# Vector-engine weight path for part of the last unit, re-homed setup buffers, and a task scheduler without its tuning tables

A Trainium2 kernel in Tile, reviewed for correctness before it was run.

## The reference

~~~python
import numpy as np
import jax
import jax.numpy as jnp
def _softmax(x, axis=-1):
    return jax.nn.softmax(x, axis=axis)
def _gelu(x):
    return jax.nn.gelu(x, approximate=True)
def _silu(x):
    return jax.nn.silu(x)
def _sigmoid(x):
    return jax.nn.sigmoid(x)
def _layernorm(x, axis=-1, eps=1e-5):
    m = jnp.mean(x, axis=axis, keepdims=True)
    v = jnp.var(x, axis=axis, keepdims=True)
    return (x - m) / jnp.sqrt(v + eps)
def _scatter_add(tgt, idx, src, axis=0):
    return tgt.at[idx].add(src)
def _segment_sum(src, seg, n):
    return jax.ops.segment_sum(src, seg, n)
kernel_name = 'mk_adj_preln_d1_adj_64_b566e2'
def setup_inputs(seed: int = 0):
    np.random.seed(seed)
    _w = jnp.asarray
    def _rec_inputs():
        import jax
        import jax.numpy as jnp
        _gk = jax.random.key(seed)
        x = -9.806e-05 + 1 * jax.random.normal(jax.random.fold_in(_gk, 1), (4096, 64), jnp.float32)
        _w = (1.0 + jnp.arange(4096, dtype=jnp.float32)) ** -0.5
        _w = _w / _w.mean()
        _pij = jnp.clip(0.00390625 * _w[:, None] * _w[None, :], 0.0, 1.0)
        _a = jax.random.uniform(jax.random.fold_in(_gk, 2), (4096, 4096)) < _pij
        _af = _a.astype(jnp.float32)
        adj = _af
        return x, adj
    x, adj = _rec_inputs()
    def _L0_gnn_setup():
        import jax, jax.numpy as jnp
        import numpy as np
        N, D_IN, D_OUT = (8192, 64, 64)
        MAX_NEIGH = 100
        DECAY = 0.5
        key = jax.random.key(seed)
        k1, k2, k3, k4 = jax.random.split(key, 4)
        stdv = 1.0 / np.sqrt(D_OUT)
        inputs = {'input': jax.random.normal(k1, (N, D_IN), dtype=jnp.float32), 'adj': jax.random.randint(k2, (N, N), 0, 2).astype(jnp.float32), 'weight': jax.random.uniform(k3, (D_IN, D_OUT), minval=-stdv, maxval=stdv, dtype=jnp.float32), 'bias': jax.random.uniform(k4, (D_OUT,), minval=-stdv, maxval=stdv, dtype=jnp.float32)}
        return inputs
    _L0_gnn_all = _L0_gnn_setup()
    _L0_gnn_in = {k: v for k, v in _L0_gnn_all.items() if k in ('weight', 'bias', )}
    del _L0_gnn_all
    return {
        "x": x,
        "adj": adj,
        "L0_gnn_weight": _L0_gnn_in["weight"],
        "L0_gnn_bias": _L0_gnn_in["bias"],
    }
def reference(x, adj, L0_gnn_weight, L0_gnn_bias):
    import jax
    import jax.numpy as jnp
    def _L0_gnn_ref(input, adj, weight, bias):
        import jax, jax.numpy as jnp
        import numpy as np
        N, D_IN, D_OUT = (8192, 64, 64)
        MAX_NEIGH = 100
        DECAY = 0.5
        support = input @ weight
        mask = (adj != 0).astype(support.dtype)
        rank = jnp.cumsum(mask, axis=1)
        deg = rank[:, -1:]
        k = jnp.minimum(deg, float(MAX_NEIGH))
        pos = rank - (deg - k)
        w = mask * jnp.where(pos > 0, DECAY ** (k - pos), 0.0)
        out = w @ support + bias
        return out
    h = jnp.maximum(_layernorm(x, axis=-1), 0.0)
    x = x + _L0_gnn_ref(h, adj, L0_gnn_weight, L0_gnn_bias)
    return x
~~~

## The kernel before

This version passed the check below.

~~~python
from contextlib import ExitStack
import concourse.bass as bass
import concourse.tile as tile
from concourse import mybir
from concourse.masks import make_identity
from concourse._compat import with_exitstack
F32 = mybir.dt.float32
F32R = mybir.dt.float32r
BF16 = mybir.dt.bfloat16
F16 = mybir.dt.float16
I8 = mybir.dt.int8
I32 = mybir.dt.int32
U32 = mybir.dt.uint32
U8 = mybir.dt.uint8
AF = mybir.ActivationFunctionType
ALU = mybir.AluOpType
AX = mybir.AxisListType
PE_E, DVE_E, ACT_E, POOL_E = (nc_engine for nc_engine in (
    mybir.EngineType.PE, mybir.EngineType.DVE, mybir.EngineType.Activation, mybir.EngineType.Pool))
MAX_NEIGH = 100
EPS = 1e-5
OFF = 104
SUB = 32
UNIT = 2.0 ** -9
LN2 = 0.6931471805599453
@with_exitstack
def kernel_body(
    ctx: ExitStack,
    tc: tile.TileContext,
    x: bass.AP,
    adj: bass.AP,
    weight: bass.AP,
    bias: bass.AP,
    out: bass.AP,
):
    nc = tc.nc
    P = 128
    N, D = x.shape
    B = N // P
    E = 4
    H = 2
    HB = B // H
    CB = HB // E
    RT = N // P
    HT = RT // H
    TG = 4
    W = TG * P
    G = RT // TG
    UNITS = [(g, c * P * E, n) for g in range(G) for c, n in ((4, 4), (0, 4))]
    U = len(UNITS)
    UT = [(u, tt) for u in range(U) for tt in range(TG)]
    NT = len(UT)
    POS = [sum(UNITS[v][2] for v, _ in UT[:n]) // 2 for n in range(NT + 1)]
    NP = 2 * CB
    NA = 8
    NV = 5
    NB = 2
    const = ctx.enter_context(tc.tile_pool(name="const", bufs=1))
    setup = ctx.enter_context(tc.tile_pool(name="setup", bufs=1))
    apool = ctx.enter_context(tc.tile_pool(name="apool", bufs=NA))
    bpool = ctx.enter_context(tc.tile_pool(name="bpool", bufs=6))
    mpool = ctx.enter_context(tc.tile_pool(name="mpool", bufs=3))
    wpool = ctx.enter_context(tc.tile_pool(name="wpool", bufs=NP + 4))
    dpool = ctx.enter_context(tc.tile_pool(name="dpool", bufs=2))
    bhpool = ctx.enter_context(tc.tile_pool(name="bhpool", bufs=3))
    opool = ctx.enter_context(tc.tile_pool(name="opool", bufs=1))
    ps_t = ctx.enter_context(tc.tile_pool(name="ps_t", bufs=NB, space=bass.MemoryType.PSUM))
    ps_v = ctx.enter_context(tc.tile_pool(name="ps_v", bufs=NV, space=bass.MemoryType.PSUM))
    ps_a = ctx.enter_context(tc.tile_pool(name="ps_a", bufs=1, space=bass.MemoryType.PSUM))
    adj_v = adj.rearrange("(r p t) n -> p r t n", r=H, t=HT)
    out_v = out.rearrange("(r p t) d -> p r t d", r=H, t=HT)
    tiles = {}
    xt = apool.tile([P, N // H], F32, tag="a_sb", name="xt")
    xr = const.tile([P, H, HT, D], F32, name="xr")
    xr_v = x.rearrange("(r p t) d -> p r t d", r=H, t=HT)
    def load(n):
        u, tt = UT[n]
        g, c0, cb = UNITS[u]
        t = g * TG + tt
        tiles[n] = apool.tile([P, N // H], F32, tag="a_sb", name="a_sb")
        nc.sync.dma_start(tiles[n][:, :cb * E * P], adj_v[:, t // HT, t % HT, c0:c0 + cb * E * P])
    def fetch(r):
        nc.sync.dma_start(xr[:, r, :, :], xr_v[:, r, :, :])
    w2 = setup.tile([P, H, D], F32, name="w2")
    bias_sb = const.tile([P, 1], F32, name="bias_sb")
    def load_rest():
        nc.sync.dma_start(bias_sb[:D], bias.rearrange("(d o) -> d o", o=1))
    junk = setup.tile([P, W], BF16, name="junk")
    nc.vector.memset(junk, 0.0)
    nc.vector.memset(w2, 0.0)
    nc.vector.memset(bias_sb, 0.0)
    for h in range(H):
        nc.scalar.dma_start(w2[h * D:(h + 1) * D, h, :], weight)
    pi = setup.tile([P, 6], I32, name="pi")
    nc.gpsimd.iota(pi[:, 0:1], pattern=[[0, 1]], base=0, channel_multiplier=1)
    bits = setup.tile([P, 5], I32, name="bits")
    for i, b in enumerate((4, 96, 3, 31, 24)):
        nc.gpsimd.memset(bits[:, i:i + 1], b)
    thr, later, excess = {}, {}, {}
    for cb in sorted({cb for g, c0, cb in UNITS}):
        thr[cb] = setup.tile([P, 4, SUB], F32, name=f"thr{cb}")
        later[cb] = const.tile([P, 2, P], F16, name=f"later{cb}")
        excess[cb] = const.tile([P, 1], F32, name=f"excess{cb}")
        nc.gpsimd.memset(thr[cb], 4096.0)
        nc.gpsimd.iota(thr[cb][:, :, 4:4 + 4 * cb].rearrange("p j (a f c) -> p j a f c", f=2, c=4),
                       pattern=[[1, 4]] + [[32, 2]] * (cb == CB) + [[16, 2], [4, 4]], base=0, channel_multiplier=0,
                       allow_small_or_imprecise_dtypes=True)
        nc.gpsimd.memset(thr[cb][:, :, 0:1], -1.0)
    idx = setup.tile([P, 2, 4, SUB], F32, name="idx")
    nc.gpsimd.iota(idx, pattern=[[8, 2], [1, 4], [0, SUB]], base=4, channel_multiplier=0, allow_small_or_imprecise_dtypes=True)
    base = 257 * OFF + 1088 * (OFF - SUB + 1)
    fours = setup.tile([P, 2, 4], F32, name="fours")
    nc.gpsimd.iota(fours[:, 0, :], pattern=[[1, 4]], base=20, channel_multiplier=0, allow_small_or_imprecise_dtypes=True)
    for i, c in enumerate((1088 * UNIT, 2.0 ** 23 * UNIT, base * UNIT // 1, base * UNIT % 1)):
        nc.gpsimd.memset(fours[:, 1, i:i + 1], c)
    lane = setup.tile([P, 4, SUB], F32, name="lane")
    nc.gpsimd.iota(lane, pattern=[[0, 4], [1, SUB]], base=0, channel_multiplier=0, allow_small_or_imprecise_dtypes=True)
    ident = const.tile([P, P], F32, name="ident")
    make_identity(nc, ident)
    less = setup.tile([P, H, D], F32, name="less")
    nc.vector.memset(less, 0.0)
    ones = setup.tile([P, H], F32, name="ones")
    nc.vector.memset(ones, 0.0)
    for h in range(H):
        nc.vector.memset(ones[h * D:(h + 1) * D, h:h + 1], 1.0)
    for h in range(H):
        q = slice(h * D, (h + 1) * D)
        nc.vector.tensor_scalar(less[q, h, :], ident[q, q], -1.0 / D, None, op0=ALU.add)
    tri = const.tile([P, P], F16, name="tri")
    nc.gpsimd.memset(tri, 1.0)
    nc.gpsimd.affine_select(out=tri, in_=tri, compare_op=ALU.is_gt, fill=0.0, base=0,
                            pattern=[[-1, P]], channel_multiplier=1)
    nc.gpsimd.affine_select(out=tri.rearrange("p (b l) -> p b l", l=SUB), in_=tri.rearrange("p (b l) -> p b l", l=SUB),
                            compare_op=ALU.is_ge, fill=0.0, base=SUB - 1, pattern=[[SUB, 4], [0, SUB]], channel_multiplier=-1)
    nc.gpsimd.affine_select(out=tri, in_=tri, compare_op=ALU.not_equal, fill=-float(OFF), base=0,
                            pattern=[[-1, P]], channel_multiplier=1)
    band = const.tile([P, 2 * SUB - 4], F16, name="band")
    nc.gpsimd.memset(band, 0.0)
    for q in range(4):
        nc.gpsimd.memset(band[q * SUB:(q + 1) * SUB, SUB - 4 + q:SUB - 3 + q], 1.0)
    over = setup.tile([P, 1], F16, name="over")
    nc.gpsimd.memset(over, 136.0)
    floor = const.tile([P, 1], F32, name="floor")
    nc.gpsimd.memset(floor, -38.0 * LN2)
    pf = setup.tile([P, 6], F32, name="pf")
    row = pf[:, 4:5]
    where = const.tile([P, 2, P], F16, name="where")
    one = setup.tile([P, 1], F32, name="one")
    used = setup.tile([P, 2], F32, name="used")
    def order_of(cb):
        sub = setup.tile([P, 2], F32, name=f"sub{cb}")
        nc.vector.scalar_tensor_tensor(sub[:, 0:1], pf[:, 1:2], 8.0 if cb == CB else 2.0, pf[:, 3:4], op0=ALU.mult, op1=ALU.add)
        nc.vector.scalar_tensor_tensor(sub[:, 0:1], pf[:, 2:3], 0.125, sub[:, 0:1], op0=ALU.mult, op1=ALU.add)
        nc.vector.tensor_scalar(sub[:, 1:2], sub[:, 0:1], 16.0, None, op0=ALU.add)
        nc.vector.memset(sub[:1, 0:1], 4000.0)
        for f in range(2):
            nc.vector.tensor_scalar(later[cb][:, f, :], thr[cb].rearrange("p j r -> p (j r)"), sub[:, f:f + 1], used[:, f:f + 1],
                                    op0=ALU.is_lt, op1=ALU.mult)
    def constants(n):
        if n == 0:
            nc.vector.tensor_tensor(pi[:, 1:], pi[:, 0:1].to_broadcast([P, 5]), bits, op=ALU.bitwise_and)
            nc.vector.tensor_copy(pf, pi)
            nc.vector.tensor_scalar(used, pf[:, 5:6].to_broadcast([P, 2]), 8.0, None, op0=ALU.is_equal)
            nc.vector.memset(used[:1, 0:1], 1.0)
            nc.vector.tensor_scalar(one, row, 20.0, -1.0, op0=ALU.is_ge, op1=ALU.mult)
        elif n == 1:
            col = setup.tile([P, 5], F32, name="col")
            nc.vector.scalar_tensor_tensor(col[:, :4], fours[:, 0, :], row, fours[:, 1, :], op0=ALU.is_equal, op1=ALU.mult)
            nc.vector.reduce_sum(col[:, 4:5], col[:, 1:4], axis=AX.X)
            fixed = setup.tile([P, 4, SUB], F32, name="fixed")
            nc.vector.tensor_scalar(fixed, lane, col[:, 0:1], col[:, 4:5], op0=ALU.mult, op1=ALU.add)
            row4 = setup.tile([P, 1], F32, name="row4")
            nc.vector.tensor_scalar(row4, row, -4.0, None, op0=ALU.add)
            pick = setup.tile([P, 2, P], F32, name="pick")
            idx_v = idx.rearrange("p a j l -> p a (j l)")
            nc.vector.tensor_scalar(pick, idx_v, row, 2.0 ** -8, op0=ALU.is_equal, op1=ALU.mult)
            nc.vector.scalar_tensor_tensor(pick, idx_v, row4, pick, op0=ALU.is_equal, op1=ALU.add)
            nc.vector.scalar_tensor_tensor(where, pick, 256 * UNIT,
                                           fixed.rearrange("p j l -> p (j l)").unsqueeze(1).to_broadcast([P, 2, P]),
                                           op0=ALU.mult, op1=ALU.add)
    hr = const.tile([P, B, 2, D], F32R, name="hr")
    xs = setup.tile([P, B, D], F32, name="xs")
    sq = xs.rearrange("p (b s) d -> p b (s d)", s=2)
    rx = setup.tile([P, HB, P], F32, name="rx")
    none = ps_a.tile([P, W], F32, tag="acc", name="none")
    def warm(n):
        for i in range(n):
            nc.tensor.matmul(none, junk[:, :P], junk, start=True, stop=True)
    pxs, sqs, ns = {}, {}, {}
    def turn(h, t0):
        pv = pxs[h, t0] = ps_v.tile([P, P, 4], F32, tag="v", name="px")
        for t in range(4):
            nc.tensor.transpose(pv[:D, :, t], xr[:, h, t0 + t, :], ident)
    def turned(h, t0):
        to = xt.rearrange("d (p t) -> d p t", t=HT)[h * D:(h + 1) * D, :, t0:t0 + 4]
        nc.scalar.activation(to, pxs.pop((h, t0))[:D], AF.Copy)
    def center(n):
        pxs[n] = ps_v.tile([P, W], F32, tag="v", name="pc")
        nc.tensor.matmul(pxs[n], less.rearrange("p h d -> p (h d)"), xt[:, n * W:(n + 1) * W], start=True, stop=True)
    def groups(of, n):
        return of[:, 4 * n:4 * n + 4, :].rearrange("p j (c l) -> p c j l", l=SUB)
    def square(n):
        nc.scalar.activation(groups(sq, n), pxs[n].rearrange("p (c j l) -> p c j l", c=4, j=4), AF.Square, scale=D ** -0.5)
    def relu(n):
        nc.scalar.activation(groups(rx, n), pxs.pop(n).rearrange("p (c j l) -> p c j l", c=4, j=4), AF.Relu)
    def spread(n):
        if n == 0:
            pxs["var"] = ps_v.tile([P, W], F32, tag="v", name="pd")
        for b in range(4 * n, 4 * n + 4):
            nc.tensor.matmul(pxs["var"][:, H * b:H * (b + 1)], sq[:, b, :], ones, start=True, stop=True)
    def root():
        var, ns["y"], ns["t"] = (setup.tile([P, HB, H], F32, name=n) for n in ("var", "y", "t"))
        nc.vector.tensor_scalar(var, pxs.pop("var")[:, :HB * H].rearrange("p (b h) -> p b h", h=H), EPS, 2.0 ** -76, op0=ALU.add, op1=ALU.mult)
        nc.vector.tensor_scalar(ns["y"].bitcast(I32), var.bitcast(I32), 1, None, op0=ALU.logical_shift_right)
        nc.vector.tensor_scalar(ns["y"].bitcast(I32), ns["y"].bitcast(I32), -1.0, 1597463007.0, op0=ALU.mult, op1=ALU.add)
        ns["v"] = var
    def power():
        y, t, v = ns["y"], ns["t"], ns["v"]
        nc.gpsimd.tensor_scalar(v, v, -0.5, None, op0=ALU.mult)
        for i in range(3):
            nc.gpsimd.tensor_tensor(t, y, y, op=ALU.mult)
            nc.gpsimd.tensor_tensor(t, t, v, op=ALU.mult)
            nc.gpsimd.tensor_scalar(t, t, 1.5, None, op0=ALU.add)
            nc.gpsimd.tensor_tensor(y, y, t, op=ALU.mult)
    def support(n):
        pp = pxs["s", n] = ps_v.tile([P, 4, H, D], F32, tag="v", name="pp")
        for b in range(4):
            nc.tensor.matmul(pp[:, b, :, :], rx[:, 4 * n + b, :], w2.rearrange("p h d -> p (h d)"), start=True, stop=True)
    def scale(n):
        nc.vector.tensor_mul(xs.rearrange("p (h b) d -> p b h d", h=H)[:, 4 * n:4 * n + 4, :, :], pxs.pop(("s", n)),
                             ns["y"][:, 4 * n:4 * n + 4, :].unsqueeze(3).to_broadcast([P, 4, H, D]))
    def piece(h, i):
        return slice(h * HB + i * HB // 2, h * HB + (i + 1) * HB // 2)
    def first(h, i):
        nc.scalar.activation(hr[:, piece(h, i), 0, :], xs[:, piece(h, i), :], AF.Copy)
    def second(h, i):
        nc.vector.tensor_sub(hr[:, piece(h, i), 1, :], xs[:, piece(h, i), :], hr[:, piece(h, i), 0, :].bitcast(F32))
    def count(cb):
        r = SUB * cb
        px = pxs["count", cb] = ps_v.tile([P, W], F32, tag="v", name="pn")
        nc.tensor.matmul(px[:, :1], later[cb][:r, 1, :], over[:r], start=True, stop=True)
    def counted(cb):
        nc.vector.tensor_scalar(excess[cb], pxs.pop(("count", cb))[:, :1], one, None, op0=ALU.add)
    masks, words, wts, accs, tots, pts, sums8, behind, vs, signed = {}, {}, {}, {}, {}, {}, {}, {}, {}, (2, 3, 5, 6, 12)
    def convert(n):
        cb = UNITS[UT[n][0]][2]
        m8 = bpool.tile([P, CB * P, E], U8, name="m8")
        m_v, a_v = m8[:, :cb * P, :], tiles.pop(n)[:, :cb * P * E]
        if cb == CB:
            m_v, a_v = m_v.rearrange("p q e -> p e q"), a_v.rearrange("p (e q) -> p e q", e=E)
        else:
            m_v, a_v = m_v.rearrange("p q (a f) -> p a f q", f=2), a_v.rearrange("p (f a q) -> p a f q", f=2, a=2)
        if n in signed:
            nc.scalar.activation(m_v.bitcast(I8), a_v, AF.Sign)
        else:
            nc.vector.tensor_scalar(m_v, a_v, 0.0, 64.0, op0=ALU.not_equal, op1=ALU.add)
        words[n] = m8
    def transpose(n, c0, c1):
        u, tt = UT[n]
        if tt == 0 and c0 == 0:
            masks[u] = mpool.tile([P, CB, W, 2], F16, name="mt")
        if c0 == 0:
            pts[n] = ps_t.tile([P, CB, P], F32, tag="t", name="pt")
        m32 = words[n].rearrange("p q e -> p (q e)").bitcast(F32)
        for c in range(c0, c1):
            nc.tensor.transpose(pts[n][:, c, :], m32[:, c * P:(c + 1) * P], ident)
    def settle(n):
        u, tt = UT[n]
        cb = UNITS[u][2]
        mw = masks[u].rearrange("p c i e -> p c (i e)").bitcast(U32)[:, :cb, tt * P:(tt + 1) * P]
        pt = pts.pop(n).bitcast(U32)[:, :cb, :]
        words.pop(n)
        if n in signed:
            nc.vector.tensor_scalar(mw, pt, 0x01010101, 0x40404040, op0=ALU.bitwise_and, op1=ALU.bitwise_or)
        else:
            nc.vector.tensor_copy(mw, pt)
    def totals(u):
        tot = pts[u, "n"] = ps_t.tile([P, W], F32, tag="t", name="tot")
        for a in range(2):
            for c in range(UNITS[u][2]):
                nc.tensor.matmul(tot[SUB * c:SUB * (c + 1), :], band[:, SUB - 12 - 4 * a:2 * SUB - 12 - 4 * a],
                                 masks[u][:, c, :, a], start=(a == 0), stop=(a == 1), skip_group_check=True)
    def bytes_of(u, f):
        r = SUB * UNITS[u][2]
        if u not in sums8:
            sums8[u] = dpool.tile([P, 2, W], F16, name="sums8")
        return sums8[u][:r, f, :], pts[u, "n"][:r].bitcast(U8).rearrange("p (i f) -> p f i", f=4)[:, 1 + f, :]
    def split(u):
        nc.scalar.activation(*bytes_of(u, 0), AF.Copy)
    def divide(u):
        nc.vector.tensor_copy(*bytes_of(u, 1))
    def halved(u):
        pts.pop((u, "n"))
    def carry(u):
        nc.gpsimd.tensor_copy(sums8[u][:1, 0, :], behind[u - 1][:1, :])
    def suffix(u):
        cb = UNITS[u][2]
        r = SUB * cb
        sums = sums8.pop(u)
        px = pts[u, "s"] = ps_t.tile([P, W], F32, tag="t", name="ps")
        for f in range(2):
            nc.tensor.matmul(px, later[cb][:r, f, :], sums[:r, f, :], start=(f == 0), stop=(f == 1))
    def clamp(u):
        behind[u] = bhpool.tile([P, W], F16, name="behind")
        nc.vector.tensor_scalar(behind[u], pts.pop((u, "s")), excess[UNITS[u][2]], float(MAX_NEIGH), op0=ALU.subtract, op1=ALU.min)
    def place(u, a):
        for j in range(4):
            v = vs[u, 4 * a + j] = ps_v.tile([P, W], F32, tag="v", name="v")
            q = slice(SUB * j, SUB * (j + 1))
            nc.tensor.matmul(v, where[q, a, :], behind[u][q, :], start=True, stop=False, skip_group_check=True)
        for c in range(4):
            for j in range(4):
                q = slice(SUB * j, SUB * (j + 1))
                m = masks[u][q, c, :, a] if UNITS[u][2] == CB else masks[u][q, c % 2, :, c // 2]
                nc.tensor.matmul(vs[u, 4 * a + j][SUB * c:SUB * (c + 1), :], tri[q, q], m, start=False, stop=True,
                                 skip_group_check=True)
    def weigh(u, k):
        wts[u, k] = wpool.tile([P, 2, W], F32R, name="wk")
        nc.scalar.activation(wts[u, k], vs.pop((u, k)).bitcast(U8).rearrange("p (i f) -> p f i", f=4)[:, :2, :], AF.Exp, scale=-LN2, bias=floor)
    def block(u, k):
        return UNITS[u][1] // P + k // 4 * 8 + k % 4
    def aggregate(u, k):
        g, c0, cb = UNITS[u]
        if k == 0 and c0 + cb * E * P == N:
            accs[g] = ps_a.tile([P, W], F32, tag="acc", name="acc")
        wk = wts.pop((u, k))
        for s in range(2):
            nc.tensor.matmul(accs[g], hr[:, block(u, k) + 4 * s, :, :].rearrange("p s d -> p (s d)"), wk[:, s, :],
                             start=(k == s == 0 and c0 + cb * E * P == N), stop=(c0 == 0 and (k, s) == (2 * cb - 1, 1)))
    sums = {}
    def drain(g, part=None):
        w = W if part is None else W // 2
        sums[g, part] = opool.tile([P, w if part == 1 else W], F32, name="acc_part" if part == 1 else "acc_sb")
        r = slice((part or 0) * w, (part or 0) * w + w)
        if part == 1:
            nc.vector.tensor_scalar(sums[g, part], accs[g][:, r], bias_sb, None, op0=ALU.add)
        else:
            nc.scalar.activation(sums[g, part][:, :w], accs[g][:, r], AF.Identity, bias=bias_sb)
    def turn_back(g, part=None):
        if ("o", g) not in pts:
            pts["o", g] = ps_t.tile([P, TG, 2, D], F32, tag="t", name="po")
        n = TG if part is None else TG // 2
        for tt in range(n):
            nc.tensor.transpose(pts["o", g][:, (part or 0) * n + tt, :, :].rearrange("p s d -> p (s d)"),
                                sums[g, part][:, tt * P:(tt + 1) * P], ident)
    def finish(g, part=None):
        r = slice(0, TG) if part is None else slice(part * TG // 2, (part + 1) * TG // 2)
        t = slice(g * TG % HT + r.start, g * TG % HT + r.stop)
        o = xr[:, g * TG // HT, t, :]
        nc.vector.tensor_add(o, pts["o", g][:, r, 0, :], o)
        nc.vector.tensor_add(o, pts["o", g][:, r, 1, :], o)
        if part is not None:
            (nc.sync if part else nc.scalar).dma_start(out_v[:, g * TG // HT, t, :], o)
    def store(r):
        n = HT - TG if r else HT
        nc.sync.dma_start(out_v[:, r, :n, :], xr[:, r, :n, :])
    shift = {"aggregate": 56.5, "carry": -33, "center": -22.5, "clamp": -3, "constants": 17.5, "convert": 38.5, "drain": -32.5,
             "finish": -27, "first": -5.5, "order_of": -3, "place": 1, "power": -38.5, "relu": 13, "root": 21, "scale": 32.5,
             "second": 66, "settle": -19.5, "split": -26, "spread": -11.5, "square": 8.5, "suffix": 15.5, "support": 28.5,
             "totals": -2.5, "transpose": 1, "turn": 15, "turn_back": 55, "turned": 13.5, "weigh": 17.5}
    own = {
           "aggregate": {(0, 0): 6, (0, 1): 10, (0, 2): -1, (0, 4): -11, (0, 5): 21, (0, 6): -8, (0, 7): -1, (1, 0): -1, (1, 1): -1, (1, 3): 7, (1, 4): -8, (1, 5): -1},
           "carry": {(1,): -20}, "center": {(0,): 26, (1,): 62, (2,): 2, (3,): 1}, "clamp": {(0,): -2, (1,): 8, (2,): -1},
           "constants": {(0,): 5, (1,): -2},
           "convert": {(10,): -1, (11,): -16, (12,): -10, (13,): 12, (14,): -15, (15,): 12, (2,): 20, (3,): -8, (4,): -31, (7,): -6, (8,): -7, (9,): 2},
           "count": {(2,): 1, (4,): -10}, "counted": {(2,): -18, (4,): -19},
           "first": {(0, 0): -2, (0, 1): 19, (1, 0): -2, (1, 1): -9}, "order_of": {(2,): 4},
           "place": {(1, 0): 2, (1, 1): -8, (2, 0): 16}, "relu": {(0,): 24, (1,): 1, (3,): 2}, "root": {(): -17},
           "scale": {(1,): 12, (2,): 1, (3,): -5}, "second": {(0, 0): -2, (0, 1): -12, (1, 0): -5},
           "settle": {(0,): 5, (1,): -8, (10,): 5, (11,): 15, (12,): 4, (13,): 1, (14,): 21, (2,): -5, (3,): -8, (4,): 8, (5,): -4, (6,): -1, (7,): 24, (8,): 5, (9,): -2},
           "split": {(1,): 6, (2,): 2}, "spread": {(0,): -5, (1,): 1, (2,): 4, (3,): 1}, "square": {(0,): 2, (1,): 10, (2,): 4},
           "suffix": {(0,): -8, (1,): 20}, "support": {(0,): 5, (2,): -3, (3,): 8}, "totals": {(0,): 14, (1,): -8},
           "transpose": {(0, 2, 4): 4, (1, 0, 2): -3, (1, 2, 4): -6, (10, 0, 2): -7, (10, 2, 4): -6, (11, 0, 2): 16, (11, 2, 4): 5, (12, 0, 2): 8, (12, 2, 4): -5, (13, 0, 2): 8, (13, 2, 4): 4, (14, 0, 2): -1, (14, 2, 4): -8, (2, 0, 2): -11, (3, 0, 2): -2, (3, 2, 4): -4, (4, 0, 2): 26, (4, 2, 4): 19, (5, 0, 2): 6, (5, 2, 4): -3, (6, 0, 2): 4, (6, 2, 4): 14, (7, 0, 2): 14, (7, 2, 4): -1, (8, 0, 2): 4, (9, 2, 4): -6},
           "turn": {(0, 0): -2, (0, 12): 5, (0, 4): 5, (0, 8): 16, (1, 0): -10, (1, 12): -9, (1, 4): -8, (1, 8): 6},
           "turned": {(0, 12): 12, (0, 4): -4, (1, 0): 4, (1, 12): 16, (1, 8): 8},
           "weigh": {(0, 0): 11, (0, 1): -2, (0, 2): -4, (0, 3): -1, (0, 4): 8, (0, 6): 3, (0, 7): -1, (1, 0): -6, (1, 2): -18, (1, 3): 8, (1, 4): 4, (1, 6): -8}}
    tasks, kinds = {}, {}
    def task(f, args, engine, rank, hold, lag, needs, pool=None):
        kind = engine, f.__name__
        rank += shift.get(f.__name__, 0) + own.get(f.__name__, {}).get(args, 0)
        tasks[f.__name__, *args] = f, args, engine, rank, hold, lag, needs, pool
        kinds.setdefault(kind, []).append((f.__name__, *args))
    PE, DVE, ACT, POOL, SP = range(5)
    for r in range(H):
        task(fetch, (r,), SP, 0.5, 0, 0, [])
    for n in range(NT):
        slot = ("center", 3) if n == NA - 1 else ("convert", n - NA) if n >= NA else None
        task(load, (n,), SP, n, 0, 0, [slot])
    task(load_rest, (), SP, NA, 0, 0, [("load", NA - 1)])
    for h in (0, 1):
        for t0 in range(0, HT, 4):
            task(turn, (h, t0), PE, -16, 430, 680, [("fetch", h)], ("v", ("turned", h, t0)))
            task(turned, (h, t0), ACT, -16, 480, 640, [("turn", h, t0)])
    for n in range(4):
        task(center, (n,), PE, -11, 860, 1060, [("turned", 1, HT - 4)], ("v", ("relu", n)))
        task(square, (n,), ACT, -16, 490, 640, [("center", n)])
        task(relu, (n,), ACT, -15, 490, 640, [("square", n)])
    supports = [2, 3, 0, 1] if UNITS[0][2] < CB else [0, 1, 2, 3]
    for n in range(4):
        task(spread, (n,), PE, -14, 850, 1050, [("square", n)], None if n else ("v", ("root",)))
    for i, n in enumerate(supports):
        task(support, (n,), PE, -3.5, 890, 1090, [("relu", n)], ("v", ("scale", n)))
        task(scale, (n,), DVE, -20 + 2 * i, 610, 730, [("support", n), ("power",)])
    task(root, (), DVE, -13, 480, 600, [("spread", 3)])
    task(power, (), POOL, -13, 2600, 2700, [("root",)])
    task(constants, (0,), DVE, -20, 800, 850, [])
    task(constants, (1,), DVE, -14, 1700, 1750, [])
    for cb in sorted({cb for g, c0, cb in UNITS}, key=lambda cb: cb != UNITS[0][2]):
        task(order_of, (cb,), DVE, -20, 1000, 1050, [("constants", 0)])
        task(count, (cb,), PE, -9, 120, 300, [("order_of", cb)], ("v", ("counted", cb)))
        task(counted, (cb,), DVE, -9, 160, 250, [("count", cb)])
    pieces = sorted(range(4), key=lambda i: next(u for u, (g, c0, cb) in enumerate(UNITS) if c0 // P <= 8 * i < c0 // P + 4 * cb))
    for n, i in enumerate(pieces):
        task(first, (i // 2, i % 2), ACT, 1 + 4 * n, 520, 650, [("scale", i % 2 * 2 + 1), ("support", supports[-1])])
        task(second, (i // 2, i % 2), DVE, -2 + 4 * n, 610, 740, [("first", i // 2, i % 2)])
    for n, (u, tt) in enumerate(UT):
        at, cb = POS[n], UNITS[u][2]
        full, on_act = cb == CB, n in signed
        task(convert, (n,), ACT if on_act else DVE, at - 17, (2370 if full else 1250) if on_act else 1280 if full else 680,
             (2550 if full else 1430) if on_act else 1450 if full else 850, [("load", n)], ("b", ("transpose", n, cb - 2, cb)))
        for c in range(0, cb, 2):
            task(transpose, (n, c, c + 2), PE, at - 13 + c // 2, 220, 450,
                 [("convert", n)] + ([("place", u - 3, UNITS[u - 3][2] // 2 - 1)] if u > 2 else []), None if c else ("t", ("settle", n)))
        task(settle, (n,), DVE, at - 18, 610 if full else 340, 730 if full else 460, [("transpose", n, cb - 2, cb)])
    for u, (g, c0, cb) in enumerate(UNITS):
        at, full, head = POS[u * TG], cb == CB, c0 + cb * E * P == N
        task(totals, (u,), PE, at - 3, 660 if full else 560, 880 if full else 780, [("settle", u * TG + tt) for tt in range(TG)], ("t", ("halved", u)))
        task(split, (u,), ACT, at - 2.5, 560, 690, [("totals", u)])
        task(divide, (u,), DVE, at - 2.5, 600, 720, [("totals", u)])
        task(halved, (u,), POOL, at - 40, 0, 0, [("split", u), ("divide", u)])
        if not head:
            task(carry, (u,), POOL, at - 2.5, 750, 850, [("split", u), ("clamp", u - 1)])
        task(suffix, (u,), PE, at - 3.5, 450, 670, [("split" if head else "carry", u), ("divide", u)], ("t", ("clamp", u)))
        task(clamp, (u,), DVE, at - 6, 640, 760, [("suffix", u), ("counted", cb)])
        for k in range(2 * cb):
            due = at + k
            if k % 4 == 0:
                task(place, (u, k // 4), PE, due, 800, 920, [("clamp", u), ("constants", 1)], ("v", *(("weigh", u, k + j) for j in range(4))))
            task(weigh, (u, k), ACT, due + 2.5, 1000, 1130, [("place", u, k // 4)], ("w", ("aggregate", u, k)))
            piece_of = block(u, k) // (HB // 2)
            task(aggregate, (u, k), PE, due + 14, 480, 720, [("weigh", u, k), ("second", piece_of // 2, piece_of % 2)] +
                 ([("drain", g - 1)] if g and head and k == 0 else []))
        if c0 == 0:
            at = POS[(u + 1) * TG]
            if u < U - 1:
                task(drain, (g,), ACT, at, 560, 620, [("aggregate", u, 2 * cb - 1)] + ([("turn_back", g - 1)] if g else []))
                task(turn_back, (g,), PE, at + 5, 440, 660, [("drain", g)], ("t", ("finish", g)))
                task(finish, (g,), DVE, at + 2, 820, 880, [("turn_back", g)])
            else:
                for part in range(2):
                    task(drain, (g, part), DVE if part else ACT, at, 300, 350, [("aggregate", u, 2 * cb - 1)])
                    task(turn_back, (g, part), PE, at + 5, 220, 440, [("drain", g, part)])
                    task(finish, (g, part), DVE, at + 5, 400, 460, [("turn_back", g, part)])
    for r in range(H):
        task(store, (r,), SP, 1000, 0, 0, [("finish", (r + 1) * G // H - 1 - r), ("load", NT - 1)])
    places = {"v": NV, "t": NB, "b": 6, "w": NP + 4}
    ready = {None: 0}
    free = [1200, 3400, 4000, 5500, 800]
    wait = 400, 250, 250, 60, 0
    landed, taken, order = 0, {p: [] for p in places}, []
    while kinds:
        heads = []
        for kind, keys in kinds.items():
            f, args, engine, rank, hold, lag, needs, pool = tasks[keys[0]]
            if pool:
                needs = needs + (taken[pool[0]] + list(pool[1:]))[:-places[pool[0]]][-len(pool) + 1:]
            if all(r in ready for r in needs):
                heads.append((max([free[engine]] + [ready[r] for r in needs]), rank, engine, kind))
        soon, _, engine, _ = min(heads)
        _, at, kind = min((rank, at, kind) for at, rank, e, kind in heads if e == engine and at <= soon + wait[engine])
        key = kinds[kind].pop(0)
        if not kinds[kind]:
            del kinds[kind]
        f, args, _, _, hold, lag, _, pool = tasks[key]
        if pool:
            taken[pool[0]] += pool[1:]
        if f in (load, fetch):
            lag = max(landed - at, 2450) + (1280 if f is fetch else 620 * UNITS[UT[args[0]][0]][2])
            lag += 1400 if key == ("load", 6) else 0
            landed = at + lag
        ready[key] = at + lag + 60
        free[engine] = at + hold
        order.append((at, len(order), f, args))
    end = 1200
    for at, _, f, args in sorted(order, key=lambda o: o[:2]):
        if f in (turn, spread, support, count, transpose, totals, suffix, place, aggregate):
            if end is not None and at - end > 700:
                warm(int(at - end) // 430)
            end = None if f is aggregate or end is None else at + tasks[f.__name__, *args][4]
        f(*args)
    last = {}
    for i in nc.cur_bb.bb.instructions:
        if i.engine in (PE_E, DVE_E, ACT_E, POOL_E):
            if i.engine in last:
                tc.add_manual_dep(i, last[i.engine], mybir.DependencyInfo(
                    mybir.DependencyClass.NoSync, mybir.DependencyReason.DATA), reason="program order")
            last[i.engine] = i.name
_INS = ['x', 'adj', 'L0_gnn_weight', 'L0_gnn_bias']
_OUTS = [((4096, 64), 'float32')]
def kernel(**inputs):
    import numpy as _np
    import concourse.bacc as _bacc
    import concourse.tile as _tile
    from concourse import mybir as _mybir
    from concourse.bass_utils import run_bass_kernel_spmd as _run
    nc = _bacc.Bacc("TRN2", target_bir_lowering=False, num_devices=1)
    arrays, args = {}, []
    for name in _INS:
        a = _np.ascontiguousarray(inputs[name])
        arrays[f"in_{name}_dram"] = a
        args.append(nc.dram_tensor(f"in_{name}_dram", a.shape, _mybir.dt.from_np(a.dtype), kind="ExternalInput").ap())
    for i, (shape, dtype) in enumerate(_OUTS):
        dt = _mybir.dt.from_np(_np.dtype(dtype))
        args.append(nc.dram_tensor(f"out_{i}_dram", shape, dt, kind="ExternalOutput").ap())
    with _tile.TileContext(nc) as tc:
        kernel_body(tc, *args)
    r = _run(nc, [arrays], core_ids=[0])
    got = tuple(r.results[0][f"out_{i}_dram"] for i in range(len(_OUTS)))
    return got[0]
~~~

## The change

The change shortens the tail and the start of the kernel. Two weight tiles of the last unit are built on VectorE by writing a float exponent as an integer (`encode`, then `cut`), with a copy of the matching support rows scaled by 2^-11 on GpSimd (`lower`), so ScalarE has fewer exponentials at the end. The transposed input `xt` moves into a mask slot and the variance sums move into the accumulator bank, so adjacency loads and the `v` banks are not held up by setup. The hand-tuned rank tables are dropped, only two conversions stay on ScalarE, and the look-ahead windows are reset.

~~~diff
--- before.py
+++ after.py
@@ -51,8 +51,9 @@
     UT = [(u, tt) for u in range(U) for tt in range(TG)]
     NT = len(UT)
     POS = [sum(UNITS[v][2] for v, _ in UT[:n]) // 2 for n in range(NT + 1)]
     NP = 2 * CB
+    QUICK = (U - 1, 0), (U - 1, 4)
     NA = 8
     NV = 5
     NB = 2
     const = ctx.enter_context(tc.tile_pool(name="const", bufs=1))
@@ -62,16 +63,17 @@
     mpool = ctx.enter_context(tc.tile_pool(name="mpool", bufs=3))
     wpool = ctx.enter_context(tc.tile_pool(name="wpool", bufs=NP + 4))
     dpool = ctx.enter_context(tc.tile_pool(name="dpool", bufs=2))
     bhpool = ctx.enter_context(tc.tile_pool(name="bhpool", bufs=3))
+    tpool = ctx.enter_context(tc.tile_pool(name="tpool", bufs=1))
     opool = ctx.enter_context(tc.tile_pool(name="opool", bufs=1))
     ps_t = ctx.enter_context(tc.tile_pool(name="ps_t", bufs=NB, space=bass.MemoryType.PSUM))
     ps_v = ctx.enter_context(tc.tile_pool(name="ps_v", bufs=NV, space=bass.MemoryType.PSUM))
     ps_a = ctx.enter_context(tc.tile_pool(name="ps_a", bufs=1, space=bass.MemoryType.PSUM))
     adj_v = adj.rearrange("(r p t) n -> p r t n", r=H, t=HT)
     out_v = out.rearrange("(r p t) d -> p r t d", r=H, t=HT)
     tiles = {}
-    xt = apool.tile([P, N // H], F32, tag="a_sb", name="xt")
+    xt = mpool.tile([P, CB, W, 2], F16, name="mt").rearrange("p c i e -> p (c i e)").bitcast(F32)
     xr = const.tile([P, H, HT, D], F32, name="xr")
     xr_v = x.rearrange("(r p t) d -> p r t d", r=H, t=HT)
     def load(n):
         u, tt = UT[n]
@@ -181,8 +183,9 @@
     hr = const.tile([P, B, 2, D], F32R, name="hr")
     xs = setup.tile([P, B, D], F32, name="xs")
     sq = xs.rearrange("p (b s) d -> p b (s d)", s=2)
     rx = setup.tile([P, HB, P], F32, name="rx")
+    low = {uk: const.tile([P, 2, 2, D], F32R, name=f"low{i}") for i, uk in enumerate(QUICK)}
     none = ps_a.tile([P, W], F32, tag="acc", name="none")
     def warm(n):
         for i in range(n):
             nc.tensor.matmul(none, junk[:, :P], junk, start=True, stop=True)
@@ -204,9 +207,9 @@
     def relu(n):
         nc.scalar.activation(groups(rx, n), pxs.pop(n).rearrange("p (c j l) -> p c j l", c=4, j=4), AF.Relu)
     def spread(n):
         if n == 0:
-            pxs["var"] = ps_v.tile([P, W], F32, tag="v", name="pd")
+            pxs["var"] = ps_a.tile([P, W], F32, tag="acc", name="pd")
         for b in range(4 * n, 4 * n + 4):
             nc.tensor.matmul(pxs["var"][:, H * b:H * (b + 1)], sq[:, b, :], ones, start=True, stop=True)
     def root():
         var, ns["y"], ns["t"] = (setup.tile([P, HB, H], F32, name=n) for n in ("var", "y", "t"))
@@ -240,9 +243,9 @@
         px = pxs["count", cb] = ps_v.tile([P, W], F32, tag="v", name="pn")
         nc.tensor.matmul(px[:, :1], later[cb][:r, 1, :], over[:r], start=True, stop=True)
     def counted(cb):
         nc.vector.tensor_scalar(excess[cb], pxs.pop(("count", cb))[:, :1], one, None, op0=ALU.add)
-    masks, words, wts, accs, tots, pts, sums8, behind, vs, signed = {}, {}, {}, {}, {}, {}, {}, {}, {}, (2, 3, 5, 6, 12)
+    codes, masks, words, wts, accs, tots, pts, sums8, behind, vs, signed = {}, {}, {}, {}, {}, {}, {}, {}, {}, {}, (4, 5)
     def convert(n):
         cb = UNITS[UT[n][0]][2]
         m8 = bpool.tile([P, CB * P, E], U8, name="m8")
         m_v, a_v = m8[:, :cb * P, :], tiles.pop(n)[:, :cb * P * E]
@@ -316,17 +319,28 @@
                                  skip_group_check=True)
     def weigh(u, k):
         wts[u, k] = wpool.tile([P, 2, W], F32R, name="wk")
         nc.scalar.activation(wts[u, k], vs.pop((u, k)).bitcast(U8).rearrange("p (i f) -> p f i", f=4)[:, :2, :], AF.Exp, scale=-LN2, bias=floor)
+    def encode(u, k):
+        codes[u, k] = tpool.tile([P, 2, W], I32, name="code")
+        nc.vector.tensor_scalar(codes[u, k], vs.pop((u, k)).bitcast(U8).rearrange("p (i f) -> p f i", f=4)[:, :2, :],
+                                -2.0 ** 23, 100 * 2.0 ** 23, op0=ALU.mult, op1=ALU.add)
+    def cut(u, k):
+        wts[u, k] = wpool.tile([P, 2, W], F32R, name="wk")
+        nc.vector.tensor_scalar(wts[u, k], codes.pop((u, k)).bitcast(F32), 0.0, None, op0=ALU.max)
+    def lower(u, k):
+        for s in range(2):
+            nc.gpsimd.tensor_scalar(low[u, k][:, s, :, :], hr[:, block(u, k) + 4 * s, :, :].bitcast(F32), 2.0 ** -11, None, op0=ALU.mult)
     def block(u, k):
         return UNITS[u][1] // P + k // 4 * 8 + k % 4
     def aggregate(u, k):
         g, c0, cb = UNITS[u]
         if k == 0 and c0 + cb * E * P == N:
             accs[g] = ps_a.tile([P, W], F32, tag="acc", name="acc")
         wk = wts.pop((u, k))
         for s in range(2):
-            nc.tensor.matmul(accs[g], hr[:, block(u, k) + 4 * s, :, :].rearrange("p s d -> p (s d)"), wk[:, s, :],
+            parts = low[u, k][:, s, :, :] if (u, k) in QUICK else hr[:, block(u, k) + 4 * s, :, :]
+            nc.tensor.matmul(accs[g], parts.rearrange("p s d -> p (s d)"), wk[:, s, :],
                              start=(k == s == 0 and c0 + cb * E * P == N), stop=(c0 == 0 and (k, s) == (2 * cb - 1, 1)))
     sums = {}
     def drain(g, part=None):
         w = W if part is None else W // 2
@@ -353,39 +367,18 @@
             (nc.sync if part else nc.scalar).dma_start(out_v[:, g * TG // HT, t, :], o)
     def store(r):
         n = HT - TG if r else HT
         nc.sync.dma_start(out_v[:, r, :n, :], xr[:, r, :n, :])
-    shift = {"aggregate": 56.5, "carry": -33, "center": -22.5, "clamp": -3, "constants": 17.5, "convert": 38.5, "drain": -32.5,
-             "finish": -27, "first": -5.5, "order_of": -3, "place": 1, "power": -38.5, "relu": 13, "root": 21, "scale": 32.5,
-             "second": 66, "settle": -19.5, "split": -26, "spread": -11.5, "square": 8.5, "suffix": 15.5, "support": 28.5,
-             "totals": -2.5, "transpose": 1, "turn": 15, "turn_back": 55, "turned": 13.5, "weigh": 17.5}
-    own = {
-           "aggregate": {(0, 0): 6, (0, 1): 10, (0, 2): -1, (0, 4): -11, (0, 5): 21, (0, 6): -8, (0, 7): -1, (1, 0): -1, (1, 1): -1, (1, 3): 7, (1, 4): -8, (1, 5): -1},
-           "carry": {(1,): -20}, "center": {(0,): 26, (1,): 62, (2,): 2, (3,): 1}, "clamp": {(0,): -2, (1,): 8, (2,): -1},
-           "constants": {(0,): 5, (1,): -2},
-           "convert": {(10,): -1, (11,): -16, (12,): -10, (13,): 12, (14,): -15, (15,): 12, (2,): 20, (3,): -8, (4,): -31, (7,): -6, (8,): -7, (9,): 2},
-           "count": {(2,): 1, (4,): -10}, "counted": {(2,): -18, (4,): -19},
-           "first": {(0, 0): -2, (0, 1): 19, (1, 0): -2, (1, 1): -9}, "order_of": {(2,): 4},
-           "place": {(1, 0): 2, (1, 1): -8, (2, 0): 16}, "relu": {(0,): 24, (1,): 1, (3,): 2}, "root": {(): -17},
-           "scale": {(1,): 12, (2,): 1, (3,): -5}, "second": {(0, 0): -2, (0, 1): -12, (1, 0): -5},
-           "settle": {(0,): 5, (1,): -8, (10,): 5, (11,): 15, (12,): 4, (13,): 1, (14,): 21, (2,): -5, (3,): -8, (4,): 8, (5,): -4, (6,): -1, (7,): 24, (8,): 5, (9,): -2},
-           "split": {(1,): 6, (2,): 2}, "spread": {(0,): -5, (1,): 1, (2,): 4, (3,): 1}, "square": {(0,): 2, (1,): 10, (2,): 4},
-           "suffix": {(0,): -8, (1,): 20}, "support": {(0,): 5, (2,): -3, (3,): 8}, "totals": {(0,): 14, (1,): -8},
-           "transpose": {(0, 2, 4): 4, (1, 0, 2): -3, (1, 2, 4): -6, (10, 0, 2): -7, (10, 2, 4): -6, (11, 0, 2): 16, (11, 2, 4): 5, (12, 0, 2): 8, (12, 2, 4): -5, (13, 0, 2): 8, (13, 2, 4): 4, (14, 0, 2): -1, (14, 2, 4): -8, (2, 0, 2): -11, (3, 0, 2): -2, (3, 2, 4): -4, (4, 0, 2): 26, (4, 2, 4): 19, (5, 0, 2): 6, (5, 2, 4): -3, (6, 0, 2): 4, (6, 2, 4): 14, (7, 0, 2): 14, (7, 2, 4): -1, (8, 0, 2): 4, (9, 2, 4): -6},
-           "turn": {(0, 0): -2, (0, 12): 5, (0, 4): 5, (0, 8): 16, (1, 0): -10, (1, 12): -9, (1, 4): -8, (1, 8): 6},
-           "turned": {(0, 12): 12, (0, 4): -4, (1, 0): 4, (1, 12): 16, (1, 8): 8},
-           "weigh": {(0, 0): 11, (0, 1): -2, (0, 2): -4, (0, 3): -1, (0, 4): 8, (0, 6): 3, (0, 7): -1, (1, 0): -6, (1, 2): -18, (1, 3): 8, (1, 4): 4, (1, 6): -8}}
-    tasks, kinds = {}, {}
+    tasks, kinds, rounds = {}, {}, {}
     def task(f, args, engine, rank, hold, lag, needs, pool=None):
         kind = engine, f.__name__
-        rank += shift.get(f.__name__, 0) + own.get(f.__name__, {}).get(args, 0)
         tasks[f.__name__, *args] = f, args, engine, rank, hold, lag, needs, pool
         kinds.setdefault(kind, []).append((f.__name__, *args))
     PE, DVE, ACT, POOL, SP = range(5)
     for r in range(H):
-        task(fetch, (r,), SP, 0.5, 0, 0, [])
+        task(fetch, (r,), SP, -1, 0, 0, [])
     for n in range(NT):
-        slot = ("center", 3) if n == NA - 1 else ("convert", n - NA) if n >= NA else None
+        slot = ("convert", n - NA) if n >= NA else None
         task(load, (n,), SP, n, 0, 0, [slot])
     task(load_rest, (), SP, NA, 0, 0, [("load", NA - 1)])
     for h in (0, 1):
         for t0 in range(0, HT, 4):
@@ -396,11 +389,11 @@
         task(square, (n,), ACT, -16, 490, 640, [("center", n)])
         task(relu, (n,), ACT, -15, 490, 640, [("square", n)])
     supports = [2, 3, 0, 1] if UNITS[0][2] < CB else [0, 1, 2, 3]
     for n in range(4):
-        task(spread, (n,), PE, -14, 850, 1050, [("square", n)], None if n else ("v", ("root",)))
+        task(spread, (n,), PE, -14, 850, 1050, [("square", n)])
     for i, n in enumerate(supports):
-        task(support, (n,), PE, -3.5, 890, 1090, [("relu", n)], ("v", ("scale", n)))
+        task(support, (n,), PE, -3.5, 890, 1090, [("relu", n), ("power",)], ("v", ("scale", n)))
         task(scale, (n,), DVE, -20 + 2 * i, 610, 730, [("support", n), ("power",)])
     task(root, (), DVE, -13, 480, 600, [("spread", 3)])
     task(power, (), POOL, -13, 2600, 2700, [("root",)])
     task(constants, (0,), DVE, -20, 800, 850, [])
@@ -419,9 +412,9 @@
         task(convert, (n,), ACT if on_act else DVE, at - 17, (2370 if full else 1250) if on_act else 1280 if full else 680,
              (2550 if full else 1430) if on_act else 1450 if full else 850, [("load", n)], ("b", ("transpose", n, cb - 2, cb)))
         for c in range(0, cb, 2):
             task(transpose, (n, c, c + 2), PE, at - 13 + c // 2, 220, 450,
-                 [("convert", n)] + ([("place", u - 3, UNITS[u - 3][2] // 2 - 1)] if u > 2 else []), None if c else ("t", ("settle", n)))
+                 [("convert", n)] + ([("place", u - 3, UNITS[u - 3][2] // 2 - 1)] if u > 2 else [("center", 3)] if u == 2 else []), None if c else ("t", ("settle", n)))
         task(settle, (n,), DVE, at - 18, 610 if full else 340, 730 if full else 460, [("transpose", n, cb - 2, cb)])
     for u, (g, c0, cb) in enumerate(UNITS):
         at, full, head = POS[u * TG], cb == CB, c0 + cb * E * P == N
         task(totals, (u,), PE, at - 3, 660 if full else 560, 880 if full else 780, [("settle", u * TG + tt) for tt in range(TG)], ("t", ("halved", u)))
@@ -434,12 +427,19 @@
         task(clamp, (u,), DVE, at - 6, 640, 760, [("suffix", u), ("counted", cb)])
         for k in range(2 * cb):
             due = at + k
             if k % 4 == 0:
-                task(place, (u, k // 4), PE, due, 800, 920, [("clamp", u), ("constants", 1)], ("v", *(("weigh", u, k + j) for j in range(4))))
-            task(weigh, (u, k), ACT, due + 2.5, 1000, 1130, [("place", u, k // 4)], ("w", ("aggregate", u, k)))
+                task(place, (u, k // 4), PE, due, 800, 920, [("clamp", u), ("constants", 1)], ("v", *(("encode" if (u, k + j) in QUICK else "weigh", u, k + j) for j in range(4))))
+            weighs = "weigh"
             piece_of = block(u, k) // (HB // 2)
-            task(aggregate, (u, k), PE, due + 14, 480, 720, [("weigh", u, k), ("second", piece_of // 2, piece_of % 2)] +
+            if (u, k) in QUICK:
+                weighs = "cut"
+                task(encode, (u, k), DVE, due - 8, 1150, 1270, [("place", u, k // 4)], ("c", ("cut", u, k)))
+                task(cut, (u, k), DVE, due - 8, 650, 770, [("encode", u, k)], ("w", ("aggregate", u, k)))
+                task(lower, (u, k), POOL, due - 8, 1200, 1300, [("second", piece_of // 2, piece_of % 2)])
+            else:
+                task(weigh, (u, k), ACT, due + 2.5, 1000, 1130, [("place", u, k // 4)], ("w", ("aggregate", u, k)))
+            task(aggregate, (u, k), PE, due + 14, 480, 720, [(weighs, u, k), ("lower", u, k) if (u, k) in QUICK else None, ("second", piece_of // 2, piece_of % 2)] +
                  ([("drain", g - 1)] if g and head and k == 0 else []))
         if c0 == 0:
             at = POS[(u + 1) * TG]
             if u < U - 1:
@@ -452,12 +452,12 @@
                     task(turn_back, (g, part), PE, at + 5, 220, 440, [("drain", g, part)])
                     task(finish, (g, part), DVE, at + 5, 400, 460, [("turn_back", g, part)])
     for r in range(H):
         task(store, (r,), SP, 1000, 0, 0, [("finish", (r + 1) * G // H - 1 - r), ("load", NT - 1)])
-    places = {"v": NV, "t": NB, "b": 6, "w": NP + 4}
+    places = {"c": 1, "v": NV, "t": NB, "b": 6, "w": NP + 4}
     ready = {None: 0}
     free = [1200, 3400, 4000, 5500, 800]
-    wait = 400, 250, 250, 60, 0
+    wait = 60, 150, 600, 60, 0
     landed, taken, order = 0, {p: [] for p in places}, []
     while kinds:
         heads = []
         for kind, keys in kinds.items():
@@ -485,9 +485,9 @@
     for at, _, f, args in sorted(order, key=lambda o: o[:2]):
         if f in (turn, spread, support, count, transpose, totals, suffix, place, aggregate):
             if end is not None and at - end > 700:
                 warm(int(at - end) // 430)
-            end = None if f is aggregate or end is None else at + tasks[f.__name__, *args][4]
+            end = None if f is spread or end is None else at + tasks[f.__name__, *args][4]
         f(*args)
     last = {}
     for i in nc.cur_bb.bb.instructions:
         if i.engine in (PE_E, DVE_E, ACT_E, POOL_E):
~~~

## The check

The check is the build for the chip, then a run in the instruction-level simulator with its race detector on. The run must end, and the outputs must be finite and agree with the reference within bounds. The ways it can end:

A. it passes
B. a data race: two accesses to the same memory (SBUF, PSUM or DRAM) that nothing orders, a PSUM bank conflict among them
C. a semaphore race: a wait that different increments can meet, or an increment or clear that is not ordered with a wait and can change what the wait sees
D. deadlock or hang: instructions wait on each other for ever, whether the build finds the cycle, the simulator stops, or the run times out
E. NaN or inf turns up in an output or on the way
F. wrong values: finite, but they differ from the reference by more than the check allows
G. a read of memory that was never written or still holds another tile's data, or an access out of bounds
H. the build refuses the kernel: no space, an operand or instruction that the hardware rules do not allow, or a check of the builder such as low-precision accumulation
I. the chip stops the program with an error

## The review, before the run

**SBUF space: least trusted.** Every pool is opened on the same `ExitStack` and stays open, so the per-partition sizes add up.

- `apool`: 8 × 8192 = 65536
- `wpool`: `NP + 4` = 12 × 4096 = 49152
- `mpool`: 3 × 8192 = 24576
- `bpool`: 6 × 2048 = 12288
- `dpool` 4096, `bhpool` 3072, `opool` 2048 + 1024 = 3072
- `const`: `hr` 16384, `xr` 8192, the rest about 2016
- `setup`: `xs` 8192, `rx` 8192, the rest about 6368

The old version comes to about 211136 bytes. The Trainium skill's "SBUF — State Buffer" gives 224 KiB per partition on trn2, less 16 KiB of DMA-descriptor scratch. That leaves about 208 KiB, or 212992 bytes, so roughly 1.8 KiB was free.

The change adds `tpool.tile([P, 2, W], I32, name="code")`, 4096 bytes, and two `low{i}` tiles of 2·2·64·4 = 1024 bytes each. That is 6144 more. Moving `xt` frees nothing: it shared an `a_sb` slot before and shares an `mt` slot now, and both pools keep their `bufs`. No other pool shrank. The new total is about 217280 bytes, some 4.2 KiB over. Only a smaller scratch carve-out than the documented one would let it build.

**`xt` in `mpool`.** The size matches: 4·512·2 fp16 is 2048 fp32. Three slots hold `xt`, `masks[0]` and `masks[1]`. `masks[2]` is first written after transposes that need `("center", 3)`, the last reader of `xt`. `masks[3]` waits for `place(0, 1)`. Safe.

**`pd` in `ps_a`.** This one bank serves `none`, `pd` and the `accs`. Warm-up matmuls end because `end = None if f is spread`, and any warm-up before the first `spread` is emitted ahead of it. The first `aggregate` follows `second`, `first`, `scale`, `power` and `root`, so `pd` has been read by then. `spread` writes 16·2 = 32 columns and `root` reads 32. Safe.

**Slots and order.** `code` has one buffer, and `encode(15,4)` needs `cut(15,0)` through pool `"c"`. `wk` slots are taken by both `weigh` and `cut` and freed by `aggregate`; the ring of 12 covers both. `place` names `encode` as the release for QUICK banks. A load now waits only for `convert(n - 8)`, correct since `xt` left `apool`. Emission follows a simulated feasible order, so no slot cycle is visible.

**QUICK numerics.** The code is (100 − byte)·2^23, which is exact in fp32 and within int32. Read as a float it is 2^(−27−byte), against 2^(−38−byte) from `weigh`. The factor 2^11 is cancelled by `2.0 ** -11` in `lower`.

Byte 101 would read as −inf. A zero mask gives at least `OFF` = 104. A set mask gives the count of later neighbours. Unit 15 covers rows from 2060 up, where the expected degree is about 11, so 101 is not reached. Bytes of 104 and above become finite negative floats that `max` clears.

**`lower` indexing.** `block(15,0)` is 0 and uses blocks 0 and 4 in piece 0. `block(15,4)` is 8 and uses blocks 8 and 12 in piece 1. Both wait for the right `second`, and `aggregate` waits for `lower`.

**Dtypes.** The strided uint8 read of PSUM on VectorE already exists in `divide`. Float scalars into an int32 output already exist in `root`. A GpSimd write to float32r is new and carries a small builder risk.

**`signed` = (4, 5).** `convert` and `settle` both test the same tuple, so the encodings agree. The ScalarE conversions cannot starve the six `m8` slots: load 12 needs `convert(4)`, and load 4 lands well before tiles 6 to 11.

**PSUM.** Still 2 + 5 + 1 = 8 banks.

Chances: A 0.24, B 0.01, C 0.01, D 0.04, E 0.02, F 0.03, G 0.01, H 0.63, I 0.01.

Forecast: H.

## The result

The version was refused by the build.

~~~text
ValueError: Not enough space for pool "tpool" with 4 kb per partition, max_allocated=0 in MemoryType.SB. There was 2.65625 kb per partition left
  Pool allocated at kernel.py:67
  line 516, in kernel: kernel_body(tc, *args)
~~~

## The repair

A later version passed the same check. Against the failing version:

~~~diff
--- before.py
+++ after.py
@@ -64,7 +64,6 @@
     wpool = ctx.enter_context(tc.tile_pool(name="wpool", bufs=NP + 4))
     dpool = ctx.enter_context(tc.tile_pool(name="dpool", bufs=2))
     bhpool = ctx.enter_context(tc.tile_pool(name="bhpool", bufs=3))
-    tpool = ctx.enter_context(tc.tile_pool(name="tpool", bufs=1))
     opool = ctx.enter_context(tc.tile_pool(name="opool", bufs=1))
     ps_t = ctx.enter_context(tc.tile_pool(name="ps_t", bufs=NB, space=bass.MemoryType.PSUM))
     ps_v = ctx.enter_context(tc.tile_pool(name="ps_v", bufs=NV, space=bass.MemoryType.PSUM))
@@ -87,7 +86,7 @@
     bias_sb = const.tile([P, 1], F32, name="bias_sb")
     def load_rest():
         nc.sync.dma_start(bias_sb[:D], bias.rearrange("(d o) -> d o", o=1))
-    junk = setup.tile([P, W], BF16, name="junk")
+    junk = setup.tile([P, 2 * P], BF16, name="junk")
     nc.vector.memset(junk, 0.0)
     nc.vector.memset(w2, 0.0)
     nc.vector.memset(bias_sb, 0.0)
@@ -188,7 +187,7 @@
     none = ps_a.tile([P, W], F32, tag="acc", name="none")
     def warm(n):
         for i in range(n):
-            nc.tensor.matmul(none, junk[:, :P], junk, start=True, stop=True)
+            nc.tensor.matmul(none[:, :2 * P], junk[:, :P], junk, start=True, stop=True)
     pxs, sqs, ns = {}, {}, {}
     def turn(h, t0):
         pv = pxs[h, t0] = ps_v.tile([P, P, 4], F32, tag="v", name="px")
@@ -321,7 +320,7 @@
         wts[u, k] = wpool.tile([P, 2, W], F32R, name="wk")
         nc.scalar.activation(wts[u, k], vs.pop((u, k)).bitcast(U8).rearrange("p (i f) -> p f i", f=4)[:, :2, :], AF.Exp, scale=-LN2, bias=floor)
     def encode(u, k):
-        codes[u, k] = tpool.tile([P, 2, W], I32, name="code")
+        codes[u, k] = apool.tile([P, N // H], F32, tag="a_sb", name="code").bitcast(I32)[:, :2 * W].rearrange("p (f i) -> p f i", f=2)
         nc.vector.tensor_scalar(codes[u, k], vs.pop((u, k)).bitcast(U8).rearrange("p (i f) -> p f i", f=4)[:, :2, :],
                                 -2.0 ** 23, 100 * 2.0 ** 23, op0=ALU.mult, op1=ALU.add)
     def cut(u, k):
@@ -433,7 +432,7 @@
             piece_of = block(u, k) // (HB // 2)
             if (u, k) in QUICK:
                 weighs = "cut"
-                task(encode, (u, k), DVE, due - 8, 1150, 1270, [("place", u, k // 4)], ("c", ("cut", u, k)))
+                task(encode, (u, k), DVE, due - 8, 1150, 1270, [("place", u, k // 4), ("convert", NT - 2)])
                 task(cut, (u, k), DVE, due - 8, 650, 770, [("encode", u, k)], ("w", ("aggregate", u, k)))
                 task(lower, (u, k), POOL, due - 8, 1200, 1300, [("second", piece_of // 2, piece_of % 2)])
             else:
@@ -453,7 +452,7 @@
                     task(finish, (g, part), DVE, at + 5, 400, 460, [("turn_back", g, part)])
     for r in range(H):
         task(store, (r,), SP, 1000, 0, 0, [("finish", (r + 1) * G // H - 1 - r), ("load", NT - 1)])
-    places = {"c": 1, "v": NV, "t": NB, "b": 6, "w": NP + 4}
+    places = {"v": NV, "t": NB, "b": 6, "w": NP + 4}
     ready = {None: 0}
     free = [1200, 3400, 4000, 5500, 800]
     wait = 60, 150, 600, 60, 0
@@ -485,7 +484,7 @@
     for at, _, f, args in sorted(order, key=lambda o: o[:2]):
         if f in (turn, spread, support, count, transpose, totals, suffix, place, aggregate):
             if end is not None and at - end > 700:
-                warm(int(at - end) // 430)
+                warm(int(at - end) // 215)
             end = None if f is spread or end is None else at + tasks[f.__name__, *args][4]
         f(*args)
     last = {}
~~~

## Which parts matter

Each of these was run through the same check:

- the repair without its part at lines 67 to 67 (from `tpool = ctx.enter_context(tc.tile_pool(name="tpool", bufs=1))`) of the failing version: passed the check
- the repair without its part at lines 456 to 488 (from `places = {"c": 1, "v": NV, "t": NB, "b": 6, "w": NP + 4}`) of the failing version: passed the check
- only the part of the repair at lines 90 to 90 (from `junk = setup.tile([P, W], BF16, name="junk")`) of the failing version: was refused by the build ("AssertionError: matmul output free dimension mismatch: expected 256 (rhs free dimension), but got 512 /   line 516, in kernel: kernel_body(tc, *args) /   line 488, in kernel_body: warm(int(at - end) // 430)")
- only the part of the repair at lines 191 to 191 (from `nc.tensor.matmul(none, junk[:, :P], junk, start=True, stop=True)`) of the failing version: was refused by the build ("AssertionError: matmul output free dimension mismatch: expected 512 (rhs free dimension), but got 256 /   line 516, in kernel: kernel_body(tc, *args) /   line 488, in kernel_body: warm(int(at - end) // 430)")
- only the part of the repair at lines 324 to 324 (from `codes[u, k] = tpool.tile([P, 2, W], I32, name="code")`) of the failing version: was refused by the build ("ValueError: Not enough space for pool "opool" with 3 kb per partition, max_allocated=0 in MemoryType.SB. There was 2.65625 kb per partition left /   Pool allocated at kernel.py:68 /   line 516, in kernel: kernel_body(tc, *args)")
- the repair without its part at lines 90 to 90 (from `junk = setup.tile([P, W], BF16, name="junk")`) of the failing version: was refused by the build ("AssertionError: matmul output free dimension mismatch: expected 512 (rhs free dimension), but got 256 /   line 515, in kernel: kernel_body(tc, *args) /   line 487, in kernel_body: warm(int(at - end) // 215)")

## Why

The fault is an SBUF space overrun. All pools are entered on one `ExitStack`, so their per-partition sizes add up.

The change adds three allocations:

- `tpool.tile([P, 2, W], I32, name="code")` takes 2·512·4 = 4096 bytes.
- Each of the two `low` tiles, `const.tile([P, 2, 2, D], F32R, ...)`, takes 2·2·64·4 = 1024 bytes, 2048 in all.

That makes 6 KiB. Nothing else shrank. `xt` left an `a_sb` slot for an `mt` slot of the same 8192 bytes, and `bufs` stayed at `NA` and 3.

The message says 2.65625 kb was left when `tpool` asked for 4 kb. `opool` is entered after it and needs `acc_sb` (2048) plus `acc_part` (1024), which is 3 kb. The full shortfall is therefore 4 + 3 − 2.65625 = 4.34375 kb.

By the same figures the version before had 2.65625 + 2 − 3 = 1.65625 kb spare. It therefore fitted, but 6 KiB more could not. That spare figure is inferred, not printed by a tool.

Two parts of the repair recover the space, and both are needed:

- **Line 324** puts `code` in an `a_sb` slot of `apool`. The slot is already 8192 bytes, so the tile costs nothing. Applied alone it was refused at `opool`, "with 3 kb per partition" against 2.65625 kb left. 0.34375 kb (352 bytes) was still missing.
- **Lines 90 and 191** cut `junk` from 512 to 256 bf16 columns, freeing 512 bytes. That covers the 352 and leaves 160 by the same arithmetic. Line 191 narrows the warm-up output to match. Either line without the other was refused with "matmul output free dimension mismatch". These two are one edit.

This is a cure. The kernel really uses less SBUF, and no limit was raised or check bypassed.

Borrowing `a_sb` looks safe by the code. `encode` for the last unit needs `place`, which needs `clamp`, `suffix`, `totals` and then `settle` of that unit's four tiles. Those need their `transpose` and `convert` tasks. So every adjacency load has been emitted, and every adjacency tile has been converted, before a `code` tile is written. The full repair passing agrees with this.

Other parts do not bear on the refusal:

- **Line 67**, dropping `tpool`: the repair passed without it. An empty pool takes no space; with only line 324 changed, the 2.65625 kb was still left when the next pool was reached.
- **Lines 456 to 488**, dropping `"c"` from `places` and dividing by 215: the repair passed without them. The 215 only changes how many warm-up matmuls are issued.

Line 436 replaces the one-slot `"c"` pool of `encode` with a need on `("convert", NT - 2)`. No run isolates it. It changes no allocation, and the chain above already implies that need. It therefore appears unnecessary for space.

Lines 324, 90 and 191 alone would be the smallest repair these figures support (not run).

The message does not print the total capacity or each pool's size. A limit of about 208 KiB is therefore consistent with the result but not shown by it.

## On a chip

The build refuses the kernel, so nothing reaches a chip and no harm there was shown. By the Trainium skill's "SBUF — State Buffer", about 208 KiB of 224 KiB per partition is usable. If the overrun had been placed anyway, about 4.3 KiB might have fallen into the DMA-descriptor scratch, whose place in the partition no message shows; whether that would hurt a kernel whose visible DMAs all go through the sync and scalar queues is not settled.

## The review in hindsight

The forecast was right, and for the right cause. The deciding step was adding up every pool, then setting the new 6144 bytes against the small amount free. Noting that "Moving `xt` frees nothing" closed the one place where space might have come back.

The sum was slightly off. With each small tile padded to 32 bytes, the code gives exactly the review's 2016 for the rest of `const` and 6368 for the rest of `setup`, so the gap lies in the exact limit or in space that the printed code does not show; no message settles which. The review gave roughly 1.8 KiB free before and "some 4.2 KiB over" after, where the tool's figures give 1.65625 and 4.34375 kb. Its unrounded totals differ from those figures by 160 bytes. The gap did not matter against a 4 KiB shortfall, but it is as large as the margin the repair ends with.

The separate builder risk, the GpSimd write to float32r in `lower`, did not occur. The repair keeps that line and passed.

## What to carry to other kernels

When a change adds a pool or a tile to a kernel whose pools all stay open, sum every pool's tile size times `bufs` per partition and compare the new bytes with what was free. Moving a tile from one tag to another frees nothing when both tags keep their slot size and their `bufs`. The first refusal names only the first pool that does not fit, so add the later pools before deciding how much to recover. A slot of a larger tag that is idle by then can hold a temporary without more space; check in the dependency chain that its earlier tiles have been read and that no later tile of the tag is held up by it.
